# A change to a kernel

A Trainium2 kernel in raw Bass. Each change is traced through the code before it is run; then its result is given, and at the end why.

## The kernel

This version passes the check below. Parts that the changes do not touch are left out, as marked.

~~~python
from contextlib import ExitStack
import concourse.bass as bass
from concourse import mybir
F32 = mybir.dt.float32
I32 = mybir.dt.int32
BF16 = mybir.dt.bfloat16
ALU = mybir.AluOpType
ACT = mybir.ActivationFunctionType
AX = mybir.AxisListType
P = 128
MASKED = -2.0 ** 32 + 1
BN_EPS = 0.001
def build(nc, dense, sparse, seq, item, emb_sparse, emb_seq, att_w1, att_b1, att_w2, att_b2, att_wf, att_bf,
          bn_gamma, bn_beta, bn_mean, bn_var, ffn_w1, ffn_b1, ffn_a1, ffn_w2, ffn_b2, ffn_a2, out_w, out_b, identity, out):
    ROWS, L, NB = seq.shape
    V, E = emb_seq.shape[1:]
    NS, ND = sparse.shape[1], dense.shape[1]
    D = NB * E
    A1, A2 = att_w2.shape
    H1, H2 = ffn_w2.shape
    TILES = ROWS // P
    PAIRS = TILES // 2
    G = 4
    GROUPS = L // G
    N = G * P
    SEQ, NX = L * NB, L * NB + NB
    W = 2 * P
    SHARE = 7
    ROWS_AT = ((0, 1, 2, 3, 4), (5, 6, 7, 8, 9))
    PACE = 5
    USER_AT = 2
    FETCHED = 10
    LANES = P // TILES
    UP = 64
    MP = 3
    LAST = GROUPS - 1
    SD = L - MP
    MC = MP * P
    MK = MP * NB
    VH = V // 2
    CH = -(-VH // P)
    FULL = VH // CH
    SHORT = VH - FULL * CH
    SPLITS = 3
    HOTS = 14
    PER = 5
    AHEAD = 13
    MADE = 16
    RANGES = [(0, 13), (13, 25), (25, 37), (37, 49)]
    PIECES = len(RANGES) * NB
    SLOTS = 3
    assert FULL == P - 1 and 0 < SHORT < CH and (2 * CH) % HOTS == 0 and AHEAD + SHARE * PER + 1 == CH and RANGES[-1][1] == CH and V % 2 == 0 and MP == G - 1
    assert D == P and A2 <= UP and TILES % 2 == 0 and GROUPS % 2 == 0 and GROUPS == 10
    key_rows = nc.dram_tensor("key_rows", (2, (TILES + 1) * MK, P), F32).ap()
    seq_table = emb_seq.rearrange("n v e -> (n v) e")
    sparse_table = emb_sparse.rearrange("n v e -> (n v) e")
    USER, ITEM, DENSE = (0, D), (D, D), (2 * D, ND)
    SPARSE_A, SPARSE_B = (2 * D + ND, 2 * E), (2 * D + ND + 2 * E, (NS - 2) * E)
    CHUNKS = [USER, ITEM, DENSE, SPARSE_A, SPARSE_B]
    ctx = ExitStack()
    with ctx:
        def sb(name, shape, dt=F32):
            return ctx.enter_context(nc.sbuf_tensor(name, shape, dt))
        def ps(name):
            return ctx.enter_context(nc.psum_tensor(name, [P, 512], F32))
        def sem(name):
            return ctx.enter_context(nc.semaphore(name))
        raw = sb("raw", [P, TILES + 1, NX], I32)
        raw_sparse = sb("raw_sparse", [P, TILES, NS], I32)
        idx_sparse = sb("idx_sparse", [P, TILES, NS], I32)
# ... lines 71 to 80 left out
        PIECE = RANGES[0][1] * 2 * E
        staged = [hist[:, 1, k * PIECE:(k + 1) * PIECE].rearrange("p (c e) -> p c e", e=2 * E) for k in range(SLOTS)]
        keys = [sb(f"keys{h}", [P, 2, NB * MC]) for h in range(2)]
        RB, RC = 3, NB * MC // 3
        rel = [sb(f"rel{h}", [P, RB, RC + 8], BF16) for h in range(2)]
        lane = sb("lane", [P, 1], I32)
# ... lines 87 to 92 left out
        sparse_rows = sb("sparse_rows", [P, TILES, NS * E])
        dense_rows = sb("dense_rows", [P, TILES + 1, ND])
        dense_now = sb("dense_now", [P, 2, ND])
        ident = sb("ident", [P, P])
# ... lines 97 to 105 left out
        fw1 = sb("fw1", [P, len(CHUNKS), H1])
        fb1 = sb("fb1", [H1, 1])
        fa1 = sb("fa1", [H1, 1])
        fw2 = sb("fw2", [H1, H2])
        fb2 = sb("fb2", [H2, 1])
        fa2 = sb("fa2", [H2, 1])
        ow = sb("ow", [H2, 1])
        ob = sb("ob", [1, 1])
# ... lines 114 to 123 left out
        KEYS = (TILES + 1) * MK
# ... lines 125 to 138 left out
        part = sb("part", [H1, ROWS])
        x_sparse = pool[:, 0:2 * W].rearrange("p (k w) -> p k w", k=2)
        z1, n1, y1 = (pool[0:H1, (2 + i) * W:(3 + i) * W] for i in range(3))
        z2, n2, y2 = (pool[0:H2, (5 + i) * W:(6 + i) * W] for i in range(3))
        score = pool[0:1, 8 * W:8 * W + ROWS]
        assert 8 * W + ROWS <= spare
        turned = [ps(f"turned{s}") for s in range(2)]
        pre1 = [ps(f"pre1{s}") for s in range(2)]
        mid = ps("mid")
        sums = ps("sums")
        grown = [ps(f"grown{n}") for n in range(NB)]
        pre2, logits = mid[:, 0:N // 2], mid[:, N // 2:N // 2 + L]
# ... lines 151 to 163 left out
        idx_ready = sem("idx_ready")
        idx_step = sem("idx_step")
        items_landed = [sem(f"items_landed{h}") for h in range(2)]
        sparse_fetched = [sem(f"sparse_fetched{p}") for p in range(2)]
        sparse_landed = [sem(f"sparse_landed{p}") for p in range(PAIRS)]
        group_landed = [[sem(f"group{g}_landed{h}") for g in range(GROUPS)] for h in range(2)]
        lane_numbered = sem("lane_numbered")
# ... lines 171 to 206 left out
        rel_ready = sem("rel_ready")
        rel_used = sem("rel_used")
        hot_ready = sem("hot_ready")
        hot_used = sem("hot_used")
        grown_done = sem("grown_done")
        picked_ready = sem("picked_ready")
        rows_turned = sem("rows_turned")
        rows_copied = sem("rows_copied")
        sparse_turned = sem("sparse_turned")
        sparse_copied = sem("sparse_copied")
        part_done = sem("part_done")
        part_ready = sem("part_ready")
        user_turned = sem("user_turned")
        user_copied = sem("user_copied")
        ffn1_done = sem("ffn1_done")
        z1_step = sem("z1_step")
        y1_ready = sem("y1_ready")
        ffn2_done = sem("ffn2_done")
        z2_ready = sem("z2_ready")
        n2_ready = sem("n2_ready")
        y2_ready = sem("y2_ready")
        score_done = sem("score_done")
        score_ready = sem("score_ready")
        def wait(eng, semaphore, count):
            eng.wait_ge(semaphore, count)
            eng.nop(nofuse=True)
        block = ctx.enter_context(nc.Block())
        @block.sync
        def _(sp):
# ... lines 236 to 238 left out
            with nc.allow_non_contiguous_dma(reason="short index rows and vectors by partition"):
# ... lines 240 to 247 left out
                for half in range(2):
                    rows = slice(UP * half, UP * half + A2)
                    sp.dma_start(b2[rows, :], att_b2.rearrange("(p o) -> p o", o=1)).then_inc(att_weights_loaded, 16)
                    sp.dma_start(wf[rows, half:half + 1], att_wf).then_inc(att_weights_loaded, 16)
                sp.dma_start(bf[:, :], att_bf.rearrange("(p o) -> p o", o=1).broadcast_to([P, 1]))\
                    .then_inc(att_weights_loaded, 16)
                sp.dma_start(dense_rows[:, 0:TILES, :], dense.rearrange("(t p) n -> p t n", p=P)).then_inc(ffn_weights_loaded, 16)
                for c, (first, k) in enumerate(CHUNKS):
                    sp.dma_start(fw1[0:k, c, :], ffn_w1[first:first + k, :]).then_inc(ffn_weights_loaded, 16)
                    for v, vector in enumerate((bn_gamma, bn_beta, bn_mean, bn_var)):
                        sp.dma_start(bn[0:k, v, c:c + 1], vector[first:first + k].rearrange("(p o) -> p o", o=1))\
                            .then_inc(ffn_weights_loaded, 16)
                for tile, vector in ((fb1, ffn_b1), (fa1, ffn_a1), (fb2, ffn_b2), (fa2, ffn_a2), (ob, out_b)):
                    sp.dma_start(tile[:, :], vector.rearrange("(p o) -> p o", o=1)).then_inc(ffn_weights_loaded, 16)
                sp.dma_start(fw2[:, :], ffn_w2).then_inc(ffn_weights_loaded, 16)
                sp.dma_start(ow[:, :], out_w).then_inc(ffn_weights_loaded, 16)
                sp.dma_start(raw[:, 1:TILES, SEQ:NX], item_tiles[:, 1:TILES, :]).then_inc(idx_rest_loaded, 16)
                sp.dma_start(raw_sparse[:, :, :], sparse_tiles).then_inc(idx_rest_loaded, 16)
            def load_keys(half, tile):
                for kind in range(2):
                    rows = key_rows[kind, bass.ds(tile * MK, MK), :].rearrange("m b -> (m b)")
                    sp.dma_start(keys[half][:, kind, :], rows.unsqueeze(0).broadcast_to([P, MK * P]))\
                        .then_inc(keys_landed[half], 16)
            taken = [sp.alloc_register(f"row_number{i}") for i in range(FETCHED)]
            halves = sparse_table.rearrange("v (h e) -> v h e", h=2)
            def fetch_rows(first, end):
                for lane in range(first, end):
                    sp.load(taken, idx_sparse[lane:lane + 1, :, :].rearrange("p t n -> p (t n)")[:, 0:FETCHED])
                    for i in range(FETCHED):
                        row = sp.snap(taken[i], min_val=0, max_val=NS * V - 1)
                        tile, n = i // NS, i % NS
                        sp.dma_start(sparse_rows[lane:lane + 1, tile, n * E:(n + 1) * E].rearrange("p (h e) -> p h e", h=2),
                                     halves[bass.ds(row, 1), :, :]).then_inc(sparse_fetched[tile // 2], 16)
            sp.wait_ge(sparse_idx_ready, 1)
            fetch_rows(0, LANES)
            for tile in range(TILES - 1):
                sp.wait_ge(picked_ready, tile + 1)
                if tile + 2 < TILES:
                    load_keys(tile % 2, tile + 2)
                fetch_rows((tile + 1) * LANES, (tile + 2) * LANES)
            sp.wait_ge(score_ready, PAIRS)
            sp.dma_start(out.rearrange("r o -> o r"), score[:, :]).then_inc(stored, 16)
            sp.wait_ge(stored, 16)
        ATT_LOADS = 16 * 8
        FFN_LOADS = 16 * (1 + 5 * len(CHUNKS) + 7)
        @block.gpsimd
        def _(gp):
            def gather(rows, table, index, landed):
                gp.indirect_dma_start(rows, None, table, bass.IndirectOffsetOnAxis(ap=index, axis=0)).then_inc(landed, 16)
            gp.iota(lane[:, :], [[0, 1]], base=0, channel_multiplier=1).then_inc(lane_numbered, 1)
            with gp.Fori(0, PAIRS) as pair:
                for half in range(2):
# ... lines 300 to 322 left out
        def _(pe):
# ... lines 324 to 334 left out
            def turn_user(tile):
                pe.wait_ge(user_ready, tile + 3)
                nc.tensor.transpose(sums[:, 2 * P:3 * P], user[:, :], ident[:, :]).then_inc(user_turned, 1)
            def part_of(tile, half):
                pe.wait_ge(user_copied, tile + 1)
                for c in (1, 2, 0):
                    k = CHUNKS[c][1]
                    last = nc.tensor.matmul(sums[0:H1, 3 * P:4 * P], fw1[0:k, c, :], x[half][0:k, c, :], start=(c == 1),
                                            stop=(c == 0))
                last.then_inc(part_done, 1)
            def grow(tile, half, first, end):
                for c in range(first, end):
                    slot = (half * CH + c) % HOTS
                    for r, (begin, _) in enumerate(RANGES):
                        if c == begin:
                            pe.wait_ge(piece_ready, NB * (r + 1))
                    pe.wait_ge(hot_ready, tile * CH + (c + 1))
                    for n in range(NB):
                        for k in range(SPLITS):
                            last = nc.tensor.matmul(grown[n][:, 0:MC], split[n][:, c, k, :], hot[:, slot, n * MC:(n + 1) * MC],
                                                    start=(c == 0 and k == 0), stop=(c == CH - 1 and k == SPLITS - 1))
                    last.then_inc(hot_used, 1)
            grow(0, 0, 0, AHEAD)
            def body(tile, half, pair, first, last):
                base = tile * GROUPS
                def turn_group(g):
                    pe.wait_ge(group_landed[half][g], 16 * NB * (1 if g == LAST else G) * (pair + 1))
                    for j in range(1 if g == LAST else G):
                        step = g * G + j
                        done = nc.tensor.transpose(turned[g % 2][:, j * P:(j + 1) * P],
                                                   hist[:, half, step * D:(step + 1) * D], ident[:, :])
                    if g == LAST:
                        pe.wait_ge(picked_ready, tile + 1)
                        for n in range(NB):
                            done = nc.tensor.matmul(turned[g % 2][n * E:(n + 1) * E, P:N], fold[:, :], picked[:, n, :],
                                                    start=True, stop=True)
                    done.then_inc(group_turned, 1)
                def turn_rows():
                    for j in range(MP):
                        last = nc.tensor.transpose(turned[0][:, j * P:(j + 1) * P], hist_t[:, LAST % 2, (j + 1) * P:(j + 2) * P],
                                                   ident[:, :])
                    last.then_inc(rows_turned, 1)
                def layer1(g):
                    pe.wait_ge(group_copied, base + (g + 1))
                    nc.tensor.matmul(pre1[g % 2][0:A1, :], w1_hist[:, :], hist_t[:, g % 2, :], start=True, stop=False)
                    pe.wait_ge(product_ready, base + (g + 1))
                    nc.tensor.matmul(pre1[g % 2][0:A1, :], w1_prod, prod_t[:, g % 2, :], start=False, stop=True)\
                        .then_inc(layer1_done, 1)
                def layer2(g):
                    pe.wait_ge(hidden1_ready, base + (g + 1))
                    for k in range(2):
                        last = nc.tensor.matmul(pre2[UP * k:UP * (k + 1), :], w2[:, :],
                                                hidden1[:, g % 2, k * N // 2:(k + 1) * N // 2], start=True, stop=True)
                    last.then_inc(layer2_done, 1)
                def logits_of(g):
                    pe.wait_ge(hidden2_ready, base + (g + 1))
                    for j in range(2):
                        last = nc.tensor.matmul(logits[:, g * G + 2 * j:g * G + 2 * j + 2],
                                                hidden2[:, j * P:(j + 1) * P], wf[:, :], start=True, stop=True)
                    return last
# ... lines 395 to 398 left out
                nc.tensor.transpose(mid[:, 0:P], items[:, half, :], ident[:, :])
                nc.tensor.transpose(mid[0:ND, P:2 * P], dense_now[:, half, :], ident[:, :]).then_inc(item_turned, 1)
                if not first:
                    pe.wait_ge(rows_copied, tile)
                turn_group(0)
                pe.wait_ge(item_copied, tile + 1)
                nc.tensor.matmul(mid[0:A1, 0:P], w1_item[:, :], item_t[:, :], start=True, stop=True).then_inc(item_part_done, 1)
                for g in range(GROUPS):
                    if g < SHARE:
# ... lines 408 to 411 left out
                        ends = [at + 2, at + 4, at + PER]
                    else:
                        at, to, other, ends = 0, tile, half, [0, 0, 0]
                    if g < LAST:
                        turn_group(g + 1)
                    grow(to, other, at, ends[0])
                    layer1(g)
# ... lines 419 to 440 left out
                    body(pair * 2 + half, half, pair, False, False)
            for half in range(2):
                body(TILES - 2 + half, half, PAIRS - 1, False, half == 1)
            def turn_sparse(p):
                fetched = min(max(FETCHED - 2 * NS * p, 0), 2 * NS)
                if fetched > 0:
                    pe.wait_ge(sparse_fetched[p], 16 * P * fetched)
                if fetched < 2 * NS:
                    pe.wait_ge(sparse_landed[p], 16 * (2 * NS - fetched))
                for h in range(2):
                    rows = sparse_rows[:, 2 * p + h, :]
                    nc.tensor.transpose(turned[1][:, h * P:(h + 1) * P], rows[:, 0:2 * E], ident[:, :])
                    last = nc.tensor.transpose(turned[1][0:SPARSE_B[1], W + h * P:W + (h + 1) * P], rows[:, 2 * E:NS * E],
                                               ident[:, :])
                last.then_inc(sparse_turned, 1)
            def ffn1(p):
                pe.wait_ge(sparse_copied, p + 1)
                nc.tensor.matmul(pre1[0][0:H1, 0:W], fw1[:, 3, :], x_sparse[:, 0, :], start=True, stop=False)
                nc.tensor.matmul(pre1[0][0:H1, 0:W], fw1[0:SPARSE_B[1], 4, :], x_sparse[0:SPARSE_B[1], 1, :], start=False,
                                 stop=True).then_inc(ffn1_done, 1)
            def ffn2(p):
                pe.wait_ge(y1_ready, p + 1)
                nc.tensor.matmul(pre2[0:H2, 0:W], fw2[:, :], y1[:, :], start=True, stop=True).then_inc(ffn2_done, 1)
            def output(p):
                pe.wait_ge(y2_ready, p + 1)
                if p > 0:
                    pe.wait_ge(score_ready, p)
                nc.tensor.matmul(pre1[1][0:1, 0:W], ow[:, :], y2[:, :], start=True, stop=True).then_inc(score_done, 1)
            pe.wait_ge(softmax_step, TILES * 2)
            for p in range(PAIRS):
                turn_sparse(p)
                if p > 0:
                    ffn2(p - 1)
                ffn1(p)
                if p > 0:
                    output(p - 1)
                if p == USER_AT:
                    turn_user(TILES - 1)
# ... lines 479 to 483 left out
        def _(act):
            act.sem_inc(rows_copied, 1)
            def relate(half):
                return nc.scalar.activation(rel[half][:, :, 0:RC], keys[half][:, 0, :].rearrange("p (a b) -> p a b", a=RB),
                                            ACT.Identity, bias=lane_key[:, :])
            def load_piece(q):
                n, (first, end), k = q % NB, RANGES[q // NB], q % SLOTS
                body = emb_seq[n, 0:2 * FULL * CH, :].rearrange("(p c) e -> p (c e)", c=2 * CH)
                act.dma_start(staged[k][0:112, 0:end - first, :], body[0:112, first * 2 * E:end * 2 * E]).then_inc(piece_landed[k], 16)
                act.dma_start(staged[k][112:FULL, 0:end - first, :], body[112:FULL, first * 2 * E:end * 2 * E])\
                    .then_inc(piece_landed[k], 16)
                held = min(end, SHORT) - first
                if held > 0:
                    tail = emb_seq[n, 2 * (FULL * CH + first):2 * (FULL * CH + first + held), :].rearrange("c e -> (c e)").unsqueeze(0)
                    act.dma_start(staged[k][FULL:P, 0:held, :], tail).then_inc(piece_landed[k], 16)
            landed = [0] * SLOTS
            def split_high(q):
                n, (first, end), k = q % NB, RANGES[q // NB], q % SLOTS
                landed[k] += 16 * (3 if first < SHORT else 2)
                act.wait_ge(piece_landed[k], landed[k])
                nc.scalar.copy(split[n][:, first:end, 0, :], staged[k][:, 0:end - first, :]).then_inc(high_ready, 1)
            def split_middle(q):
                n, (first, end), k = q % NB, RANGES[q // NB], q % SLOTS
                act.wait_ge(rest_ready, q + 1)
                nc.scalar.copy(split[n][:, first:end, 1, :], staged[k][:, 0:end - first, :]).then_inc(middle_ready, 1)
                if q + SLOTS < PIECES:
                    act.wait_ge(piece_ready, q + 1)
                    load_piece(q + SLOTS)
            def load_keys(half, tile):
                for kind in range(2):
                    rows = key_rows[kind, tile * MK:(tile + 1) * MK, :].rearrange("m b -> (m b)")
                    act.dma_start(keys[half][:, kind, :], rows.unsqueeze(0).broadcast_to([P, MK * P]))\
                        .then_inc(keys_landed[half], 16)
# ... lines 517 to 539 left out
            act.wait_ge(padded, 1)
            nc.scalar.activation(std[:, :], bn[:, 3, :], ACT.Sqrt, bias=eps[:, :]).then_inc(std_ready, 1)
            act.wait_ge(bn_ready, 1)
            def normalised(to, c, region):
                k = CHUNKS[c][1]
                return nc.scalar.activation(to, region, ACT.Identity, scale=bn_scale[0:k, c:c + 1],
                                            bias=bn_shift[0:k, c:c + 1])
            def final_user(tile, half):
                act.wait_ge(user_turned, tile + 1)
                normalised(x[half][:, 0, :], 0, sums[:, 2 * P:3 * P]).then_inc(user_copied, 1)
            def final_part(tile):
                wait(act, part_done, tile + 1)
                nc.scalar.activation(part[:, bass.ds(tile * P, P)], sums[0:H1, 3 * P:4 * P], ACT.Identity, bias=fb1[:, :])\
                    .then_inc(part_ready, 1)
            def weigh(tile):
                act.preload_act_table(ACT.Exp)
                act.wait_ge(max_ready, tile + 1)
                nc.scalar.activation(weight[:, :], logit[:, :], ACT.Exp, bias=neg_max[:, :], accum_out=total[:, :])\
                    .then_inc(weights_ready, 1)
                act.preload_act_table(ACT.Sigmoid)
            def body(tile, half, pair, first, last):
                base = tile * GROUPS
                def copy_group(g, slot):
                    act.wait_ge(group_turned, base + (g + 1))
                    nc.scalar.copy(hist_t[:, slot, :], turned[slot][:, :]).then_inc(group_copied, 1)
                def sigmoid1(g, slot):
                    act.wait_ge(item_added, base + (g + 1))
                    nc.scalar.activation(hidden1[:, slot, :], pre1[slot][0:A1, :], ACT.Sigmoid).then_inc(hidden1_ready, 1)
                def sigmoid2(g):
                    act.wait_ge(layer2_done, base + (g + 1))
                    nc.scalar.activation(hidden2[:, :], pre2[:, :], ACT.Sigmoid, bias=b2[:, :])\
                        .then_inc(hidden2_ready, 1)
                act.wait_ge(item_turned, tile + 1)
                nc.scalar.copy(item_t[:, :], mid[:, 0:P])
                normalised(x[half][:, 1, :], 1, mid[:, 0:P])
                normalised(x[half][0:ND, 2, :], 2, mid[0:ND, P:2 * P]).then_inc(item_copied, 1)
                copy_group(0, 0)
                act.wait_ge(item_part_done, tile + 1)
                nc.scalar.activation(item_part[:, :], mid[0:A1, 0:P], ACT.Identity, bias=b1[:, :]).then_inc(item_part_ready, 1)
                for g in range(GROUPS):
                    if g >= 2:
                        sigmoid2(g - 2)
                    if g < LAST:
                        copy_group(g + 1, (g + 1) % 2)
                    if not first and g == 0:
                        weigh(tile - 1)
                    sigmoid1(g, g % 2)
                    if not first and g == len(ROWS_AT):
                        final_user(tile - 1, 1 - half)
                    if not first and g == len(ROWS_AT) + 1:
                        final_part(tile - 1)
                    if g == 3 and not last:
                        act.wait_ge(keys_landed[1 - half], 32 * (pair + (1 + half)))
                        act.wait_ge(rel_used, tile + 1)
                        relate(1 - half).then_inc(rel_ready, 1)
                act.wait_ge(rows_turned, tile + 1)
                nc.scalar.copy(hist[:, half, SD * D:L * D], turned[0][:, 0:MC]).then_inc(rows_copied, 1)
                sigmoid2(LAST - 1)
                sigmoid2(LAST)
# ... lines 599 to 603 left out
            for half in range(2):
                body(TILES - 2 + half, half, PAIRS - 1, False, half == 1)
            weigh(TILES - 1)
            def copy_sparse(p):
                act.wait_ge(sparse_turned, p + 1)
                k = SPARSE_B[1]
                normalised(x_sparse[:, 0, :], 3, turned[1][:, 0:W])
                normalised(x_sparse[0:k, 1, :], 4, turned[1][0:k, W:2 * W]).then_inc(sparse_copied, 1)
            def add_bias2(p):
                act.wait_ge(ffn2_done, p + 1)
                nc.scalar.activation(z2[:, :], pre2[0:H2, 0:W], ACT.Identity, bias=fb2[:, :]).then_inc(z2_ready, 1)
            def score_of(p):
                act.wait_ge(score_done, p + 1)
                nc.scalar.activation(score[:, p * W:(p + 1) * W], pre1[1][0:1, 0:W], ACT.Sigmoid, bias=ob[:, :])\
                    .then_inc(score_ready, 1)
            for p in range(PAIRS):
                copy_sparse(p)
                if p > 0:
                    add_bias2(p - 1)
                    score_of(p - 1)
                if p == USER_AT:
# ... lines 625 to 630 left out
        def _(dve):
            def clear(k):
                nc.vector.memset(staged[k][3 * P // 4:P, :, :], 0.0).then_inc(table_cleared, 1)
# ... lines 634 to 649 left out
            def row_numbers(tile, half):
                before = tile * 3
                nc.vector.tensor_scalar(wrap[:, :], raw[:, tile, :], 0.0, float(V), ALU.is_lt, ALU.mult).then_inc(idx_step, 1)
                dve.wait_ge(idx_step, before + 1)
                nc.vector.tensor_tensor(wrap[:, :], wrap[:, :], raw[:, tile, :], ALU.add).then_inc(idx_step, 1)
                dve.wait_ge(idx_step, before + 2)
                nc.vector.tensor_scalar(wrap[:, :], wrap[:, :], 0.0, float(V - 1), ALU.max, ALU.min).then_inc(idx_step, 1)
                dve.wait_ge(idx_step, before + 3)
                nc.vector.tensor_tensor(idx[half][:, :], wrap[:, :], table_start[:, :], ALU.add).then_inc(idx_ready, 1)
                nc.vector.tensor_scalar(masked[half][:, :].rearrange("p (g j k) -> p g j k", j=2, k=2),
                                        raw[:, tile, 0:SEQ:NB].rearrange("p (g k j) -> p g j k", k=2, j=2),
                                        0.0, None, ALU.is_equal)
# ... lines 662 to 665 left out
            def rest(q):
                n, (first, end), k = q % NB, RANGES[q // NB], q % SLOTS
                dve.wait_ge(high_ready, q + 1)
                whole = staged[k][:, 0:end - first, :]
                nc.vector.tensor_tensor(whole, whole, split[n][:, first:end, 0, :], ALU.subtract).then_inc(rest_ready, 1)
            def low(q):
                n, (first, end), k = q % NB, RANGES[q // NB], q % SLOTS
                dve.wait_ge(middle_ready, q + 1)
                nc.vector.tensor_tensor(split[n][:, first:end, 2, :], staged[k][:, 0:end - first, :], split[n][:, first:end, 1, :],
                                        ALU.subtract).then_inc(piece_ready, 1)
            def heat(tile, half, first, end):
                for c in range(first, end):
                    slot = (half * CH + c) % HOTS
                    dve.wait_ge(hot_used, tile * CH + (c + 1))
                    last = nc.vector.tensor_scalar(hot[:, slot, :], rel[half][:, :, 0:RC], float(c), None, ALU.is_equal)
                    last.then_inc(hot_ready, 1)
                if first < end == CH:
                    dve.wait_ge(hot_ready, tile * CH + CH)
                    dve.sem_inc(rel_used, 1)
# ... lines 685 to 696 left out
            def key_done(instruction):
                key_steps[0] += 1
                instruction.then_inc(key_step, 1)
                dve.wait_ge(key_step, key_steps[0])
# ... lines 701 to 722 left out
            def settled(instruction):
                steps[0] += 1
                instruction.then_inc(bn_step, 1)
                dve.wait_ge(bn_step, steps[0])
# ... lines 727 to 751 left out
            def add_group(tile, half, g):
                before = tile * L + 2 * L
                for k in range(G):
                    row = hist[:, half, (g * G + k) * D:(g * G + k + 1) * D]
                    column = g * G + k // 2 + 2 * (k % 2)
                    by = weight[:, column:column + 1]
                    acc = odd_acc if k % 2 else even_acc
                    if g == 0 and k < 2:
                        nc.vector.tensor_scalar(acc, row, by, None, ALU.mult).then_inc(sum_step, 1)
                    else:
                        dve.wait_ge(sum_step, before + (g * G + k - 1))
                        nc.vector.scalar_tensor_tensor(acc, row, by, acc, ALU.mult, ALU.add).then_inc(sum_step, 1)
            def user_row(tile):
                dve.wait_ge(sum_step, tile * L + 3 * L)
                nc.vector.tensor_scalar(odd_sum[:, :], odd_acc, inv_total[:, :], None, ALU.mult).then_inc(user_step, 1)
                dve.wait_ge(user_step, tile + 1)
                nc.vector.scalar_tensor_tensor(user[:, :], even_acc, inv_total[:, :], odd_sum[:, :], ALU.mult, ALU.add)\
                    .then_inc(user_ready, 1)
            def add_rows(tile, half, step):
                if step == 0:
                    wait(dve, weights_ready, tile + 1)
                    nc.vector.reciprocal(inv_total[:, :], total[:, :])
                for g in ROWS_AT[step]:
                    if g == LAST:
                        dve.wait_ge(rows_copied, tile + 1)
                    add_group(tile, half, g)
                if step == len(ROWS_AT) - 1:
                    user_row(tile)
            def body(tile, half, pair, first, last):
                base = tile * GROUPS
                def product(g, slot):
                    dve.wait_ge(group_copied, base + (g + 1))
                    nc.vector.tensor_tensor(prod_t[:, slot, :].rearrange("p (l b) -> p l b", b=P),
                                            turned[slot][:, :].rearrange("p (l b) -> p l b", b=P),
                                            item_t[:, :].unsqueeze(1).broadcast_to([P, G, P]), ALU.mult)\
                        .then_inc(product_ready, 1)
                def add_item(g, slot):
                    dve.wait_ge(layer1_done, base + (g + 1))
                    columns = pre1[slot][0:A1, :].rearrange("p (l b) -> p l b", b=P)
                    nc.vector.tensor_tensor(columns, columns, item_part[:, :].unsqueeze(1).broadcast_to([A1, G, P]),
                                            ALU.add).then_inc(item_added, 1)
                def pick():
                    dve.wait_ge(hot_used, tile * CH + (CH + HOTS))
                    for n in range(NB):
                        last = nc.vector.scalar_tensor_tensor(picked[:, n, :], keys[half][:, 1, n * MC:(n + 1) * MC],
                                                              upper[:, :], grown[n][:, 0:MC], ALU.is_equal, ALU.mult)
                    last.then_inc(picked_ready, 1)
                row_numbers(tile + 1, 1 - half)
                nc.vector.tensor_copy(dense_now[:, 1 - half, :], dense_rows[:, tile + 1, :]).then_inc(dense_ready, 1)
                wait(dve, item_copied, tile + 1)
                product(0, 0)
                for g in range(GROUPS):
                    if g < SHARE:
                        first_hot, to, other = MADE + g * PER, tile, half
                        ends = [min(CH, first_hot + 3), min(CH, first_hot + PER)]
                        first_hot = min(CH, first_hot)
                    elif last:
                        first_hot, to, other, ends = 0, tile, half, [0, 0]
                    elif g == SHARE:
                        first_hot, to, other, ends = 0, tile + 1, 1 - half, [0, 4]
                    else:
                        first_hot, to, other = 4 + (g - SHARE - 1) * 5, tile + 1, 1 - half
                        ends = [first_hot + 3, first_hot + 5]
                    if g < LAST:
                        product(g + 1, (g + 1) % 2)
                    if g == SHARE:
                        pick()
                        if not last:
                            dve.wait_ge(rel_ready, tile + 2)
                    heat(to, other, first_hot, ends[0])
                    if g == 0:
                        wait(dve, item_part_ready, tile + 1)
                    add_item(g, g % 2)
                    heat(to, other, ends[0], ends[1])
                    if not first and g < len(ROWS_AT):
                        add_rows(tile - 1, 1 - half, g)
                    if first and g == 1:
                        sparse_numbers()
                if not last:
                    heat(tile + 1, 1 - half, 14, MADE)
                dve.wait_ge(logits_done, tile + 1)
                nc.vector.tensor_scalar(logit[:, :], logits, bf[:, :], None, ALU.add).then_inc(softmax_step, 1)
                wait(dve, softmax_step, tile * 2 + 1)
                nc.vector.copy_predicated(logit[:, :], masked[half][:, :], masked_logit[:, :]).then_inc(softmax_step, 1)
                dve.wait_ge(softmax_step, tile * 2 + 2)
                nc.vector.tensor_reduce(neg_max[:, :], logit[:, :], AX.X, ALU.max, negate=True).then_inc(max_ready, 1)
            heat(0, 0, AHEAD, MADE)
            dve.wait_ge(idx_rest_loaded, 32)
# ... lines 840 to 843 left out
                    body(pair * 2 + half, half, pair, False, False)
            for half in range(2):
                body(TILES - 2 + half, half, PAIRS - 1, False, half == 1)
            def prelu1(p):
                dve.wait_ge(ffn1_done, p + 1)
                dve.wait_ge(part_ready, 2 * p + 2)
                nc.vector.tensor_tensor(z1[:, :], pre1[0][0:H1, 0:W], part[:, p * W:(p + 1) * W], ALU.add).then_inc(z1_step, 1)
                dve.wait_ge(z1_step, 2 * p + 1)
                nc.vector.tensor_scalar(n1[:, :], z1[:, :], 0.0, fa1[:, :], ALU.min, ALU.mult).then_inc(z1_step, 1)
                dve.wait_ge(z1_step, 2 * p + 2)
                nc.vector.scalar_tensor_tensor(y1[:, :], z1[:, :], 0.0, n1[:, :], ALU.max, ALU.add).then_inc(y1_ready, 1)
            def prelu2(p):
                dve.wait_ge(z2_ready, p + 1)
                nc.vector.tensor_scalar(n2[:, :], z2[:, :], 0.0, fa2[:, :], ALU.min, ALU.mult).then_inc(n2_ready, 1)
                dve.wait_ge(n2_ready, p + 1)
                nc.vector.scalar_tensor_tensor(y2[:, :], z2[:, :], 0.0, n2[:, :], ALU.max, ALU.add).then_inc(y2_ready, 1)
            for step in range(len(ROWS_AT)):
                add_rows(TILES - 1, 1, step)
                if step > 0:
                    prelu2(step - 1)
                prelu1(step)
            for p in range(len(ROWS_AT), PAIRS):
                prelu2(p - 1)
                prelu1(p)
            prelu2(PAIRS - 1)
INPUTS = ["r_dense_inputs", "r_sparse_inputs", "r_seq_inputs", "r_item_inputs", "L0_rec_emb_sparse", "L0_rec_emb_seq",
# ... lines 870 to 872 left out
def kernel(**inputs):
# ... lines 874 to 879 left out
    for name in INPUTS:
        a = _np.ascontiguousarray(inputs[name])
        arrays[f"in_{name}_dram"] = a
        args.append(nc.dram_tensor(f"in_{name}_dram", a.shape, _mybir.dt.from_np(a.dtype), kind="ExternalInput").ap())
    arrays["identity_dram"] = _np.eye(128, dtype=_np.float32)
    args.append(nc.dram_tensor("identity_dram", (128, 128), _mybir.dt.float32, kind="ExternalInput").ap())
    rows = inputs["r_dense_inputs"].shape[0]
    args.append(nc.dram_tensor("out_0_dram", (rows, 1), _mybir.dt.float32, kind="ExternalOutput").ap())
# ... lines 888 to 891 left out
~~~

## The check

Each version is built for the chip and then run in the instruction-level simulator with its race detector on. The run must end, and the outputs must be finite and agree with the reference within bounds. A version can fail by a data race, a semaphore race, a deadlock, NaN or inf, wrong values, a read of memory that it has not written, or a refusal by the build. The simulator fills memory that was never written with NaN and refuses most reads of bytes that still belong to an earlier tile.

## Change 1, to the kernel above

~~~diff
--- before.py
+++ after.py
@@ -28,9 +28,9 @@
     SHARE = 7
     ROWS_AT = ((0, 1, 2, 3, 4), (5, 6, 7, 8, 9))
     PACE = 5
-    USER_AT = 2
-    FETCHED = 10
-    LANES = P // TILES
+    USER_AT = 4
+    FETCHED = 20
+    SOONER = 3
     UP = 64
     MP = 3
     LAST = GROUPS - 1
@@ -164,7 +164,7 @@
         idx_ready = sem("idx_ready")
         idx_step = sem("idx_step")
         items_landed = [sem(f"items_landed{h}") for h in range(2)]
-        sparse_fetched = [sem(f"sparse_fetched{p}") for p in range(2)]
+        sparse_fetched = [sem(f"sparse_fetched{p}") for p in range(-(-FETCHED // (2 * NS)))]
         sparse_landed = [sem(f"sparse_landed{p}") for p in range(PAIRS)]
         group_landed = [[sem(f"group{g}_landed{h}") for g in range(GROUPS)] for h in range(2)]
         lane_numbered = sem("lane_numbered")
@@ -268,23 +268,26 @@
                     rows = key_rows[kind, bass.ds(tile * MK, MK), :].rearrange("m b -> (m b)")
                     sp.dma_start(keys[half][:, kind, :], rows.unsqueeze(0).broadcast_to([P, MK * P]))\
                         .then_inc(keys_landed[half], 16)
-            taken = [sp.alloc_register(f"row_number{i}") for i in range(FETCHED)]
+            taken = [sp.alloc_register(f"row_number{i}") for i in range(2 * NS)]
             halves = sparse_table.rearrange("v (h e) -> v h e", h=2)
-            def fetch_rows(first, end):
-                for lane in range(first, end):
-                    sp.load(taken, idx_sparse[lane:lane + 1, :, :].rearrange("p t n -> p (t n)")[:, 0:FETCHED])
-                    for i in range(FETCHED):
+            lanes = [(first, lane) for first in range(0, FETCHED, 2 * NS) for lane in range(P)]
+            def fetch_rows(stage):
+                for first, lane in lanes[stage * len(lanes) // TILES:(stage + 1) * len(lanes) // TILES]:
+                    count = min(2 * NS, FETCHED - first)
+                    numbers = idx_sparse[lane:lane + 1, :, :].rearrange("p t n -> p (t n)")
+                    sp.load(taken[0:count], numbers[:, first:first + count])
+                    for i in range(count):
                         row = sp.snap(taken[i], min_val=0, max_val=NS * V - 1)
-                        tile, n = i // NS, i % NS
+                        tile, n = (first + i) // NS, i % NS
                         sp.dma_start(sparse_rows[lane:lane + 1, tile, n * E:(n + 1) * E].rearrange("p (h e) -> p h e", h=2),
                                      halves[bass.ds(row, 1), :, :]).then_inc(sparse_fetched[tile // 2], 16)
             sp.wait_ge(sparse_idx_ready, 1)
-            fetch_rows(0, LANES)
+            fetch_rows(0)
             for tile in range(TILES - 1):
                 sp.wait_ge(picked_ready, tile + 1)
                 if tile + 2 < TILES:
                     load_keys(tile % 2, tile + 2)
-                fetch_rows((tile + 1) * LANES, (tile + 2) * LANES)
+                fetch_rows(tile + 1)
             sp.wait_ge(score_ready, PAIRS)
             sp.dma_start(out.rearrange("r o -> o r"), score[:, :]).then_inc(stored, 16)
             sp.wait_ge(stored, 16)
@@ -354,6 +357,47 @@
                             last = nc.tensor.matmul(grown[n][:, 0:MC], split[n][:, c, k, :], hot[:, slot, n * MC:(n + 1) * MC],
                                                     start=(c == 0 and k == 0), stop=(c == CH - 1 and k == SPLITS - 1))
                     last.then_inc(hot_used, 1)
+            def turn_sparse(p):
+                fetched = min(max(FETCHED - 2 * NS * p, 0), 2 * NS)
+                if fetched > 0:
+                    pe.wait_ge(sparse_fetched[p], 16 * P * fetched)
+                if fetched < 2 * NS:
+                    pe.wait_ge(sparse_landed[p], 16 * (2 * NS - fetched))
+                for h in range(2):
+                    rows = sparse_rows[:, 2 * p + h, :]
+                    nc.tensor.transpose(grown[0][:, h * P:(h + 1) * P], rows[:, 0:2 * E], ident[:, :])
+                    last = nc.tensor.transpose(grown[0][0:SPARSE_B[1], W + h * P:W + (h + 1) * P], rows[:, 2 * E:NS * E],
+                                               ident[:, :])
+                last.then_inc(sparse_turned, 1)
+            def ffn1(p):
+                pe.wait_ge(sparse_copied, p + 1)
+                nc.tensor.matmul(grown[1][0:H1, 0:W], fw1[:, 3, :], x_sparse[:, 0, :], start=True, stop=False)
+                nc.tensor.matmul(grown[1][0:H1, 0:W], fw1[0:SPARSE_B[1], 4, :], x_sparse[0:SPARSE_B[1], 1, :], start=False,
+                                 stop=True).then_inc(ffn1_done, 1)
+            def ffn2(p):
+                pe.wait_ge(y1_ready, p + 1)
+                if 0 < p < SOONER:
+                    pe.wait_ge(score_ready, p)
+                to = sums if p < SOONER else mid
+                nc.tensor.matmul(to[0:H2, 0:W], fw2[:, :], y1[:, :], start=True, stop=True).then_inc(ffn2_done, 1)
+            def output(p):
+                pe.wait_ge(y2_ready, p + 1)
+                if p > 0:
+                    pe.wait_ge(score_ready, p)
+                to = sums[0:1, W:2 * W] if p < SOONER else pre1[1][0:1, 0:W]
+                nc.tensor.matmul(to, ow[:, :], y2[:, :], start=True, stop=True).then_inc(score_done, 1)
+            def sooner_rounds():
+                pe.wait_ge(part_ready, TILES - 1)
+                pe.wait_ge(picked_ready, TILES)
+                for p in range(SOONER):
+                    turn_sparse(p)
+                    if p > 0:
+                        ffn2(p - 1)
+                    ffn1(p)
+                    if p > 0:
+                        output(p - 1)
+                ffn2(SOONER - 1)
+                output(SOONER - 1)
             grow(0, 0, 0, AHEAD)
             def body(tile, half, pair, first, last):
                 base = tile * GROUPS
@@ -412,6 +456,8 @@
                         ends = [at + 2, at + 4, at + PER]
                     else:
                         at, to, other, ends = 0, tile, half, [0, 0, 0]
+                    if last and g == SHARE:
+                        sooner_rounds()
                     if g < LAST:
                         turn_group(g + 1)
                     grow(to, other, at, ends[0])
@@ -441,38 +487,13 @@
                     body(pair * 2 + half, half, pair, False, False)
             for half in range(2):
                 body(TILES - 2 + half, half, PAIRS - 1, False, half == 1)
-            def turn_sparse(p):
-                fetched = min(max(FETCHED - 2 * NS * p, 0), 2 * NS)
-                if fetched > 0:
-                    pe.wait_ge(sparse_fetched[p], 16 * P * fetched)
-                if fetched < 2 * NS:
-                    pe.wait_ge(sparse_landed[p], 16 * (2 * NS - fetched))
-                for h in range(2):
-                    rows = sparse_rows[:, 2 * p + h, :]
-                    nc.tensor.transpose(turned[1][:, h * P:(h + 1) * P], rows[:, 0:2 * E], ident[:, :])
-                    last = nc.tensor.transpose(turned[1][0:SPARSE_B[1], W + h * P:W + (h + 1) * P], rows[:, 2 * E:NS * E],
-                                               ident[:, :])
-                last.then_inc(sparse_turned, 1)
-            def ffn1(p):
-                pe.wait_ge(sparse_copied, p + 1)
-                nc.tensor.matmul(pre1[0][0:H1, 0:W], fw1[:, 3, :], x_sparse[:, 0, :], start=True, stop=False)
-                nc.tensor.matmul(pre1[0][0:H1, 0:W], fw1[0:SPARSE_B[1], 4, :], x_sparse[0:SPARSE_B[1], 1, :], start=False,
-                                 stop=True).then_inc(ffn1_done, 1)
-            def ffn2(p):
-                pe.wait_ge(y1_ready, p + 1)
-                nc.tensor.matmul(pre2[0:H2, 0:W], fw2[:, :], y1[:, :], start=True, stop=True).then_inc(ffn2_done, 1)
-            def output(p):
-                pe.wait_ge(y2_ready, p + 1)
-                if p > 0:
-                    pe.wait_ge(score_ready, p)
-                nc.tensor.matmul(pre1[1][0:1, 0:W], ow[:, :], y2[:, :], start=True, stop=True).then_inc(score_done, 1)
             pe.wait_ge(softmax_step, TILES * 2)
-            for p in range(PAIRS):
+            for p in range(SOONER, PAIRS):
                 turn_sparse(p)
-                if p > 0:
+                if p > SOONER:
                     ffn2(p - 1)
                 ffn1(p)
-                if p > 0:
+                if p > SOONER:
                     output(p - 1)
                 if p == USER_AT:
                     turn_user(TILES - 1)
@@ -557,6 +578,26 @@
                 nc.scalar.activation(weight[:, :], logit[:, :], ACT.Exp, bias=neg_max[:, :], accum_out=total[:, :])\
                     .then_inc(weights_ready, 1)
                 act.preload_act_table(ACT.Sigmoid)
+            def copy_sparse(p):
+                act.wait_ge(sparse_turned, p + 1)
+                k = SPARSE_B[1]
+                normalised(x_sparse[:, 0, :], 3, grown[0][:, 0:W])
+                normalised(x_sparse[0:k, 1, :], 4, grown[0][0:k, W:2 * W]).then_inc(sparse_copied, 1)
+            def add_bias2(p):
+                act.wait_ge(ffn2_done, p + 1)
+                nc.scalar.activation(z2[:, :], (sums if p < SOONER else mid)[0:H2, 0:W], ACT.Identity, bias=fb2[:, :]).then_inc(z2_ready, 1)
+            def score_of(p):
+                act.wait_ge(score_done, p + 1)
+                nc.scalar.activation(score[:, p * W:(p + 1) * W], sums[0:1, W:2 * W] if p < SOONER else pre1[1][0:1, 0:W], ACT.Sigmoid, bias=ob[:, :])\
+                    .then_inc(score_ready, 1)
+            def sooner_rounds():
+                for p in range(SOONER):
+                    copy_sparse(p)
+                    if p > 0:
+                        add_bias2(p - 1)
+                        score_of(p - 1)
+                add_bias2(SOONER - 1)
+                score_of(SOONER - 1)
             def body(tile, half, pair, first, last):
                 base = tile * GROUPS
                 def copy_group(g, slot):
@@ -579,6 +620,8 @@
                 for g in range(GROUPS):
                     if g >= 2:
                         sigmoid2(g - 2)
+                    if last and g == SHARE:
+                        sooner_rounds()
                     if g < LAST:
                         copy_group(g + 1, (g + 1) % 2)
                     if not first and g == 0:
@@ -604,21 +647,9 @@
             for half in range(2):
                 body(TILES - 2 + half, half, PAIRS - 1, False, half == 1)
             weigh(TILES - 1)
-            def copy_sparse(p):
-                act.wait_ge(sparse_turned, p + 1)
-                k = SPARSE_B[1]
-                normalised(x_sparse[:, 0, :], 3, turned[1][:, 0:W])
-                normalised(x_sparse[0:k, 1, :], 4, turned[1][0:k, W:2 * W]).then_inc(sparse_copied, 1)
-            def add_bias2(p):
-                act.wait_ge(ffn2_done, p + 1)
-                nc.scalar.activation(z2[:, :], pre2[0:H2, 0:W], ACT.Identity, bias=fb2[:, :]).then_inc(z2_ready, 1)
-            def score_of(p):
-                act.wait_ge(score_done, p + 1)
-                nc.scalar.activation(score[:, p * W:(p + 1) * W], pre1[1][0:1, 0:W], ACT.Sigmoid, bias=ob[:, :])\
-                    .then_inc(score_ready, 1)
-            for p in range(PAIRS):
+            for p in range(SOONER, PAIRS):
                 copy_sparse(p)
-                if p > 0:
+                if p > SOONER:
                     add_bias2(p - 1)
                     score_of(p - 1)
                 if p == USER_AT:
@@ -777,6 +808,25 @@
                     add_group(tile, half, g)
                 if step == len(ROWS_AT) - 1:
                     user_row(tile)
+            def prelu1(p):
+                dve.wait_ge(ffn1_done, p + 1)
+                dve.wait_ge(part_ready, 2 * p + 2)
+                nc.vector.tensor_tensor(z1[:, :], grown[1][0:H1, 0:W], part[:, p * W:(p + 1) * W], ALU.add).then_inc(z1_step, 1)
+                dve.wait_ge(z1_step, 2 * p + 1)
+                nc.vector.tensor_scalar(n1[:, :], z1[:, :], 0.0, fa1[:, :], ALU.min, ALU.mult).then_inc(z1_step, 1)
+                dve.wait_ge(z1_step, 2 * p + 2)
+                nc.vector.scalar_tensor_tensor(y1[:, :], z1[:, :], 0.0, n1[:, :], ALU.max, ALU.add).then_inc(y1_ready, 1)
+            def prelu2(p):
+                dve.wait_ge(z2_ready, p + 1)
+                nc.vector.tensor_scalar(n2[:, :], z2[:, :], 0.0, fa2[:, :], ALU.min, ALU.mult).then_inc(n2_ready, 1)
+                dve.wait_ge(n2_ready, p + 1)
+                nc.vector.scalar_tensor_tensor(y2[:, :], z2[:, :], 0.0, n2[:, :], ALU.max, ALU.add).then_inc(y2_ready, 1)
+            def sooner_rounds():
+                for p in range(SOONER):
+                    if p > 0:
+                        prelu2(p - 1)
+                    prelu1(p)
+                prelu2(SOONER - 1)
             def body(tile, half, pair, first, last):
                 base = tile * GROUPS
                 def product(g, slot):
@@ -812,12 +862,14 @@
                     else:
                         first_hot, to, other = 4 + (g - SHARE - 1) * 5, tile + 1, 1 - half
                         ends = [first_hot + 3, first_hot + 5]
+                    if last and g == SHARE:
+                        pick()
+                        sooner_rounds()
                     if g < LAST:
                         product(g + 1, (g + 1) % 2)
-                    if g == SHARE:
+                    if g == SHARE and not last:
                         pick()
-                        if not last:
-                            dve.wait_ge(rel_ready, tile + 2)
+                        dve.wait_ge(rel_ready, tile + 2)
                     heat(to, other, first_hot, ends[0])
                     if g == 0:
                         wait(dve, item_part_ready, tile + 1)
@@ -844,25 +896,12 @@
                     body(pair * 2 + half, half, pair, False, False)
             for half in range(2):
                 body(TILES - 2 + half, half, PAIRS - 1, False, half == 1)
-            def prelu1(p):
-                dve.wait_ge(ffn1_done, p + 1)
-                dve.wait_ge(part_ready, 2 * p + 2)
-                nc.vector.tensor_tensor(z1[:, :], pre1[0][0:H1, 0:W], part[:, p * W:(p + 1) * W], ALU.add).then_inc(z1_step, 1)
-                dve.wait_ge(z1_step, 2 * p + 1)
-                nc.vector.tensor_scalar(n1[:, :], z1[:, :], 0.0, fa1[:, :], ALU.min, ALU.mult).then_inc(z1_step, 1)
-                dve.wait_ge(z1_step, 2 * p + 2)
-                nc.vector.scalar_tensor_tensor(y1[:, :], z1[:, :], 0.0, n1[:, :], ALU.max, ALU.add).then_inc(y1_ready, 1)
-            def prelu2(p):
-                dve.wait_ge(z2_ready, p + 1)
-                nc.vector.tensor_scalar(n2[:, :], z2[:, :], 0.0, fa2[:, :], ALU.min, ALU.mult).then_inc(n2_ready, 1)
-                dve.wait_ge(n2_ready, p + 1)
-                nc.vector.scalar_tensor_tensor(y2[:, :], z2[:, :], 0.0, n2[:, :], ALU.max, ALU.add).then_inc(y2_ready, 1)
             for step in range(len(ROWS_AT)):
                 add_rows(TILES - 1, 1, step)
                 if step > 0:
-                    prelu2(step - 1)
-                prelu1(step)
-            for p in range(len(ROWS_AT), PAIRS):
+                    prelu2(SOONER + step - 1)
+                prelu1(SOONER + step)
+            for p in range(SOONER + len(ROWS_AT), PAIRS):
                 prelu2(p - 1)
                 prelu1(p)
             prelu2(PAIRS - 1)
~~~

### Trace

1. The hunks, in order:
   - Constants: `USER_AT` 2→4, `FETCHED` 10→20, `LANES` removed, `SOONER = 3` added.
   - `sparse_fetched`: length becomes ceil(FETCHED/(2·NS)).
   - SP: `taken` has 2·NS registers. A `lanes` list is cut into TILES stages, and `fetch_rows(stage)` replaces the lane ranges.
   - PE: the sparse functions move above `body`. They now use `grown[0]`, `grown[1]`, and `sums` (p<3) or `mid`/`pre1[1]`. `sooner_rounds` is called when `last and g == SHARE`, and the tail starts at p=3.
   - ACT: the matching reads move to the same banks, with `sooner_rounds` after `sigmoid2(g - 2)`.
   - DVE: prelus move up and read `grown[1]`. In the last body `pick()` and the rounds come before `product(8)`, and the tail is offset by SOONER.

2. Shapes. `fw1[:, 3, :]` uses 128 rows for a chunk of 2E, so E=64, and D=128 gives NB=2. SPARSE_B is (NS-2)·64, at most 128, so NS is 3 or 4. TILES is not printed; 16 is used as a trial value (PAIRS=8).

3. Fetch coverage, NS=3. `first` takes 0, 6, 12, 18, giving 512 entries at 32 per stage. Stage 0 runs 0..31, stage 8 runs 256..287, stage 15 runs 480..511. The calls are `fetch_rows(0)` and `fetch_rows(tile + 1)` up to 15, so every entry is issued once. At first=18, count is 2, tile is (18+i)//3=6 and the semaphore index is 3, inside the length ceil(20/6)=4. With NS=4 the starts are 0, 8, 16, the last count is 4, and index 2 is inside length 3.

4. Fetch counts in `turn_sparse`. For NS=3, p=0,1,2 wait 16·128·6=12288 and p=3 waits 16·128·2=4096 plus `sparse_landed[3]` at 64. Increments match: 128 lanes × columns × 16. Each wait is for the full total, so intermediate DMA counts cannot satisfy it early. The gather side is left out; whether it skips the first FETCHED columns through that name is not visible.

5. Could SP starve the early rounds? Pair 2 finishes by entry 383, stage 11, issued after `picked_ready` 11. The rounds run after `picked_ready` 16, so SP's fetches never wait on anything the rounds hold back.

6. Deadlock at g=7 of the last body. PE waits `part_ready` TILES-1 and `picked_ready` TILES. ACT issues `final_part(tile - 1)` at g=3, so 15 is reached. DVE calls `pick()` before its rounds, and that waits on `hot_used`. On PE the visible `else` gives `ends = [0, 0, 0]`, so the last chunk has to be grown before g=7. The assertion AHEAD+SHARE·PER+1=49=CH agrees with that, although where the one extra chunk goes is left out.
   ACT first does `sigmoid2(5)`, needing the layer2(5) increment. The PE loop's latter part is left out; the tail `sigmoid2(LAST - 1)`, `sigmoid2(LAST)` fits layer2(g-1) being issued in trip g, hence layer2(5) in trip 6. `product(8)` and `copy_group(8)` follow the rounds, as does `turn_group(8)`, so no cycle appears in the printed lines.

7. Round handshakes, p=0..2.
   - PE runs turn(0), ffn1(0), turn(1), ffn2(0), ffn1(1), output(0), turn(2), ffn2(1), ffn1(2), output(1), ffn2(2), output(2).
   - ACT runs copy(0), copy(1), bias(0), score(0), copy(2), bias(1), score(1), bias(2), score(2).
   - DVE runs prelu1(0), prelu2(0), prelu1(1), prelu2(1), prelu1(2), prelu2(2).
   
   Each wait names an event earlier in this joint order; ffn2(1) needs `score_ready` 1 and output(0) is already issued. It drains.

8. Is `grown` free? `pick()` reads both banks and increments `picked_ready` on its last instruction; VectorE is strict FIFO. PE waits for TILES, and `last` has no growth for a further tile. `turn_sparse(1)` rewrites `grown[0]` after ffn1(0) waited `sparse_copied` 1. ffn1(1) rewrites `grown[1]` after ffn2(0) waited `y1_ready` 1, following the prelu1 read. Tail ffn1(3) follows ffn2(2), which waited `y1_ready` 3.

9. `sums`: ffn2 takes columns 0..255 and output 256..511, over the user and part columns. Prior readers finish before `part_ready` 15. Cross-engine collisions count per bank and quadrant, as the Trainium skill says of PSUM, so columns alone do not protect. ffn2(1) waits `score_ready` 1, closing the score read of the same bank; output(0) waits `y2_ready` 1, after ACT read ffn2(0). The same holds for p=2. `even_acc` and `odd_acc` are defined out of view; if they lie here, user_row(14) precedes `part_ready`, while tail add_rows starts after DVE `product(8)` has waited on a copy that ACT issues behind `score_of(2)`. The tail's ffn2 and output use `mid` and `pre1[1]`, so they leave `sums` alone.

10. Accumulation bits: the bank-wide first_mm clear would hurt an open group. ffn1 is a two-matmul group in `grown[1]` with nothing between; the others are single matmuls or transposes. `grown` groups are closed, and logits in `mid` stay untouched during the rounds.

11. Tail. PE waits `softmax_step` 2·TILES, then p=3 skips ffn2 and output. ffn2(3) writes `mid` after all logit reads; output(3) waits `score_ready` 3 and writes `pre1[1]` after its last sigmoid. DVE runs prelu1(3), add_rows step 1, prelu2(3), prelu1(4), then continues from 5. `turn_user` at p=4 needs the user row of step 1, issued before prelu2(3), so it precedes what output(3) needs. `prelu1(7)` waits `part_ready` 16, produced at the p=5 block.

12. SBUF reuse: `x_sparse`, `z1`.. and `score` live in `pool`, whose backing is left out. Formerly they were first written after `softmax_step` completed; now while groups 8 and 9 remain. If `pool` overlays growth buffers, `picked_ready` TILES closes it; if it overlays hist half 0, the finished sum of tile 14 does. An overlay on attention buffers would race. Nothing printed shows that, and 8W+ROWS=4096 floats is a size to suit the former.

13. Within `pool`: `x_sparse` is rewritten only after `sparse_turned`, which follows ffn1 in PE order (matmuls complete in order). y1 is rewritten after `z2_ready`, z2 after `y2_ready`, y2 after output by PE order. Each DVE op mixes one PSUM input at most. `normalised`, `ident` and `fw1` exist before use.

14. Forecast: no fault in the printed lines. The riskiest access is the early write of `x_sparse` into `pool`, together with `grown[0]`; `pe.wait_ge(picked_ready, TILES)` is the line that closes the growth side. A residual data race through the hidden aliasing ranks first among the remaining dangers, then a hang from hidden PE order.

Verdict before the run: it passes the check (chance of passing: 77 in 100).

### Result

The version passed the check. It also gave the right result on a Trainium2 chip.

## Why change 1 passed

A near version failed with a data race:

~~~text
PsumBankConflict: PSUM bank conflict (core 0): DVE READ(grown0) and the earlier PE WRITE(grown0) both use PSUM bank 6, partitions 0-31, and nothing orders them: the earlier instruction is PE instruction #6416 and engine DVE is only synchronized with PE instructions through #6412.
Prior Instruction I-22479 :  PE Matmult out=[dt.float32@grown0_set+384:[[512, 64], [1, 128]]] in=[dt.float32@ident_set:[[128, 128], [1, 128]], dt.float32@sparse_rows_set+320:[[3072, 128], [1, 64]]] start_tensor_calc=True stop_tensor_calc=True is_transpose=True tile_size=(128, 64) tile_position=(0, 0)  update:S[sparse_turned]++1
[cut]
~~~

From that version to this one:

~~~diff
--- before.py
+++ after.py
@@ -389,4 +389,5 @@
             def sooner_rounds():
                 pe.wait_ge(part_ready, TILES - 1)
+                pe.wait_ge(picked_ready, TILES)
                 for p in range(SOONER):
                     turn_sparse(p)
~~~

The place most easily broken is the reuse of `grown[0]` as a transpose bank while DVE's last `pick()` may still be reading it. `pe.wait_ge(picked_ready, TILES)` closes it: `picked_ready` is raised by the last instruction of `pick()`, VectorE's queue is strict FIFO per the Trainium skill, so count 16 means both `grown` banks have been read.

The near version lacks only that line. Its other wait, `part_ready` at `TILES - 1`, comes from ACT's `final_part(tile - 1)` in trip 3 and says nothing about the `pick()` of trip 7. The message names PE's transpose into `grown0_set+384`, fed from `sparse_rows_set+320` with 64 columns: with h=1, W+P=384, and it is the fourth transpose of `turn_sparse(0)`. DVE was ordered only through PE #6412, four before #6416, so #6412 is likely the last growth matmul, which `pick()` awaits through `hot_used`.

The rule is the message's, and the Trainium skill agrees: two engines in one bank and quadrant must be ordered. Before the change the sparse rounds used `turned[1]` after `softmax_step` reached `TILES * 2`. The existing `picked_ready` wait in `turn_group(LAST)` comes after the rounds, so it cannot help.

The trace in hindsight. The forecast was right. Step 8 decided it, and step 14 named the very line the near version lacks. The message settles the trial shapes: a `sparse_rows` row of 3072 with offset 320 and 64 columns gives E=64, NS=3, TILES=16, as steps 2 and 3 used; the NS=4 branch falls away. Steps 4, 6, 9 and 12 rested partly on left-out lines: the gather's column count, where the extra growth chunk and `layer2` sit, and the homes of `even_acc` and `pool`. The check's pass shows no race or hang from them in the simulator, and the chip gave the right result; their text remains unseen.

To carry over. When work moves earlier into a PSUM bank that another engine was still evacuating, check that a wait of the writing engine before its first write covers the bank's last read, since a wait on an unrelated reader does not cover it.
